# A change to a kernel

A Trainium2 kernel in raw Bass. Each change is traced through the code before it is run; then its result is given, and at the end why.

## The inputs

From the reference program:

~~~python
kernel_name = 'mk_lm_tower_d1_tok_ids768_r4_43e9fb'
~~~

The reference program's inputs, by name, type and shape:

~~~text
x: int32 [64, 128]
L0_tok_weight: float32 [50257, 192]
L0_attn_gate1: float32 []
L0_attn_in_proj_w: float32 [1030, 192]
L0_attn_conv_w: float32 [640, 4]
L0_attn_conv_b: float32 [640]
L0_attn_dt_bias: float32 [6]
L0_attn_A_log: float32 [6]
L0_attn_D: float32 [6]
L0_attn_norm_w: float32 [384]
L0_attn_out_proj_w: float32 [192, 384]
L0_ffn_Wsc: float32 [192, 4]
L0_ffn_bsc: float32 [4]
L0_ffn_W1c: float32 [4, 192, 768]
L0_ffn_b1c: float32 [4, 768]
L0_ffn_W2c: float32 [4, 768, 192]
L0_ffn_b2c: float32 [4, 192]
L0_ffn_Wsu: float32 [192, 4]
L0_ffn_bsu: float32 [4]
L0_ffn_W1u: float32 [4, 192, 768]
L0_ffn_b1u: float32 [4, 768]
L0_ffn_W2u: float32 [4, 768, 192]
L0_ffn_b2u: float32 [4, 192]
~~~

## The kernel

This version passes the check below. Parts that the changes do not touch are left out, as marked.

~~~python
from contextlib import ExitStack
import concourse.bass as bass
from concourse import mybir
F32 = mybir.dt.float32
I32 = mybir.dt.int32
BF16 = mybir.dt.bfloat16
ALU = mybir.AluOpType
ACT = mybir.ActivationFunctionType
AX = mybir.AxisListType
ds = bass.ds
P = 128
SEQS, L = 64, 128
NT = SEQS * L
D = 192
DB = D - P
GS = 4
NG = SEQS // GS
GL = GS * L
INNER, STATE, TAPS, HD = 384, 128, 4, 64
HEADS = INNER // HD
XBC = INNER + 2 * STATE
XT, ZT = XBC // P, INNER // P
PROJ = 2 * INNER + 2 * STATE + HEADS
F = 768
FC = F // P
FH = F // 2
NE = 4
CAP = NT // NE
LIST = NT
NLIST = NE * LIST + P
DUMMY = NT
UT = 4
TL = UT * P
TT = (NT // TL + NE, (NT - CAP) // TL + NE)
TS = NT // TL
BITS = 28
SEARCH = BITS // UT
LISTING = SEARCH + 2
CREDIT = 1
MAGIC = 12582912.0
QMAX, QEPS, LNEPS = 127.0, 1e-8, 1e-5
NO_SLOT = 40000.0
STEPS = dict(quant=4, clip=4, tap=10, dt0=1, soft=12, ssd=4, h1=2, pick1=2, pick2=11, find=6)
def wait(eng, sem, value):
    if not (isinstance(value, int) and value <= 0):
        eng.wait_ge(sem, value)
def wait_apart(eng, sem, value, marks):
    if not (isinstance(value, int) and value <= 0):
        eng.wait_ge(sem, value)
        if not isinstance(value, int):
            eng.sem_inc(marks, 1)
class Chain:
    def __init__(self, eng, sem, turn, steps):
        self.eng, self.sem, self.base, self.steps, self.n = eng, sem, turn * steps, steps, 0
    def __call__(self, ins, marks=None):
        self.n += 1
        ins.then_inc(self.sem, 1)
        if marks is None:
            self.eng.wait_ge(self.sem, self.base + self.n)
        else:
            wait_apart(self.eng, self.sem, self.base + self.n, marks)
    def end(self):
        assert self.n == self.steps, (self.n, self.steps)
def stages(i, u):
    it = 4 * i + u
    return [it - k if not isinstance(it, int) or 0 <= it - k < NG else None for k in range(5)]
def earlier(i, u, k):
    return 2 * i + (u - k) // 2
def pipeline(eng, body):
    for u in range(4):
        body(0, u)
    with eng.Fori(1, NG // 4) as i:
        for u in range(4):
            body(i, u)
    for u in range(4):
        body(NG // 4, u)
def build(nc, A, out):
    with ExitStack() as ctx:
        def sb(name, shape, dt=F32, c=ctx):
            return c.enter_context(nc.sbuf_tensor(name, shape, dt))
        def sem(name):
            return ctx.enter_context(nc.semaphore(name))
        def bank(name):
            return ctx.enter_context(nc.psum_tensor(name, [P, 512], F32))
        hr_dram = nc.dram_tensor("hr_dram", [NT + P, 2 * D], F32, kind="Internal").ap()
        list_c = nc.dram_tensor("list_c", [NLIST, 1], I32, kind="Internal").ap()
        list_u = nc.dram_tensor("list_u", [NLIST, 1], I32, kind="Internal").ap()
        out_rows = out.rearrange("b l c -> (b l) c")
# ... lines 89 to 103 left out
        w1a = sb("w1a", [P, NE * F])
        w1b = sb("w1b", [P, NE * FH])
        w2s = sb("w2s", [P, NE * FC * D])
        b1s, b2s = sb("b1s", [P, NE * FC]), sb("b2s", [P, NE * D])
        turn_of = [sb(f"turn_of{m}", [1, 2, TT[m]], I32) for m in range(2)]
        turns_e = [sb(f"turns_e{m}", [1, 2, NE], I32) for m in range(2)]
        turns_n = [sb(f"turns_n{m}", [1, 1], I32) for m in range(2)]
        lst = sb("lst", [1, 4, NE])
        trow = sb("trow", [1, 4, TT[0]])
        slot_u = sb("slot_u", [P, SEQS], I32)
        iota = sb("iota", [1, TT[0]])
        base_e = sb("base_e", [1, NE])
        a = ctx.enter_context(ExitStack())
        win_a, win_b = sb("win_a", [P, PROJ], c=a), sb("win_b", [DB, PROJ], c=a)
# ... lines 118 to 156 left out
        w1a_u = sb("w1a_u", [P, NE * F])
        w1b_u = sb("w1b_u", [P, NE * FH])
        w2s_u = sb("w2s_u", [P, NE * FC * D])
# ... lines 160 to 167 left out
        ids = sb("ids", [P, UT, 1], I32)
        xg = sb("xg", [P, UT, 2 * D])
        og = sb("og", [P, UT, D])
        fx_a, fx_b = sb("fx_a", [P, 2, P]), sb("fx_b", [P, 2, P])
        NC = NE * SEQS + NE
        cnt_a, cnt_b, ones_b, lt_b = (sb(n, [P, w], BF16) for n, w in (("cnt_a", NC), ("cnt_b", NC), ("ones_b", P), ("lt_b", P)))
        ht = sb("ht", [P, 2, F])
# ... lines 175 to 177 left out
        hid, outp = ((mm0, mm1), (sg0, sg1)), (cx, yb)
        DTC, SQC, RTC, PFC, OUTC = 0, 32, 64, 96, 128
# ... lines 180 to 204 left out
        marks_dve, marks_pe, marks_pool, marks_act, marks_sp = (
            sem(f"marks_{n}") for n in ("dve", "pe", "pool", "act", "sp"))
# ... lines 207 to 210 left out
        n_w = 16 * (5 + NE)
        def of_both(name):
            return [sem(f"{name}{m}") for m in range(2)]
        f_t, f_x, f_m1, f_ge, f_m2, f_r, f_o = (of_both(n) for n in (
            "tile_transposed", "tile_x", "tile_hidden_product", "tile_gelu", "tile_out_product", "tile_rest", "tile_out"))
        f_id, f_g, f_s = ([[sem(f"{n}{m}_{u}") for u in range(UT)] for m in range(2)]
                          for n in ("tile_ids", "tile_gathered", "tile_scattered"))
        s_first = sem("first_mixture_done")
        def turn(i, body):
            for u in range(UT):
                body(i, u, i * UT + u)
        def turns(eng, m, body, start=1):
            n = 1 + eng.value_load(turns_n[m][0:1, 0:1], min_val=0, max_val=TT[m] - 1)
            with eng.Fori(start, TT[m]) as i:
                with eng.If(i < n):
                    turn(i, body)
            return n
        def load_experts(eng, to, names, done):
            w1a_, w1b_, w2_, b1_, b2_ = to
            w1, w2, b1, b2 = (A[n] for n in names)
            eng.dma_start(w1a_[:, :].rearrange("p (e f) -> p e f", e=NE), w1[:, 0:P, :].rearrange("e p f -> p e f")).then_inc(done, 16)
            for n in range(2):
                eng.dma_start(w1b_[n * DB:(n + 1) * DB, :].rearrange("p (e f) -> p e f", e=NE),
                              w1[:, P:D, n * FH:(n + 1) * FH].rearrange("e p f -> p e f")).then_inc(done, 16)
            eng.dma_start(b1_[:, :], b1).then_inc(done, 16)
            for e in range(NE):
                eng.dma_start(w2_[:, e * FC * D:(e + 1) * FC * D].rearrange("p (c n) -> p c n", c=FC),
                             w2[e].rearrange("(c p) n -> p c n", p=P)).then_inc(done, 16)
            eng.dma_start(b2_[:, :], b2).then_inc(done, 16)
        def experts_sp(sp, m):
            sp.wait_ge(s_tab, m + 1)
            if m == 0:
                sp.wait_ge(s_fill, 48)
                for p in range(2):
                    sp.wait_ge(s_sc[p], 64 * (NG // 2))
            else:
                for p in range(2):
                    sp.wait_ge(s_su[p], 64 * (NG // 2))
                sp.wait_ge(s_first, 1)
            lists = (list_c, list_u)[m]
            def body(i, u, t):
                row = sp.value_load(turn_of[m][0:1, 0, ds(i, 1)], min_val=0, max_val=NLIST - TL)
                wait_apart(sp, f_s[m][u], 16 * i, marks_sp)
                sp.dma_start(ids[:, u, :], lists[ds(row + u * P, P), :]).then_inc(f_id[m][u], 16)
            turn(0, body)
            turns(sp, m, body)
        @block.sync
        def _(sp):
            for dst_, src in (
                (xids[:, 0:SEQS], A["x_t"]), (win_a[:, :], A["w_in"][0:P, :]), (win_b[:, :], A["w_in"][P:D, :]),
# ... lines 261 to 267 left out
            ):
                sp.dma_start(dst_, src).then_inc(s_wa, 16)
            sp.wait_ge(s_const, 1)
            for lst_ in (list_c, list_u):
                sp.dma_start(lst_.rearrange("(p n) o -> p (n o)", p=P), fill[:, :]).then_inc(s_fill, 16)
            sp.dma_start(hr_dram[NT:NT + P, :], zrow[:, :]).then_inc(s_fill, 16)
            load_experts(sp, (w1a, w1b, w2s, b1s, b2s), ("w1c", "w2c", "b1c", "b2c"), s_wc)
            def body(i, u):
                g = stages(i, u)[3]
                if g is not None:
                    sp.wait_ge(s_xn2, g + 1)
                    sp.dma_start(hr_by_seq[:, ds(GS * g, GS), :], hr[:, (u + 1) % 2, :, :]).then_inc(s_st[(u + 1) % 2], 16)
            pipeline(sp, body)
            experts_sp(sp, 0)
            experts_sp(sp, 1)
        @block.gpsimd
        def _(pool):
            chain = [0]
            def link(ins):
                chain[0] += 1
                ins.then_inc(c_pool, 1)
                pool.wait_ge(c_pool, chain[0])
# ... lines 290 to 307 left out
            def gather(g, u):
                p = u % 2
                wait_apart(pool, s_ve, g - 1, marks_pool)
                nc.gpsimd.tensor_copy(gidx[:, p, :], xids[:, ds(GS * g, GS)]).then_inc(s_idx, 1)
                wait_apart(pool, s_idx, g + 1, marks_pool)
                for j in range(GS):
                    nc.gpsimd.indirect_dma_start(
                        out=gath[:, p, j, :], out_offset=None, in_=A["table"][:, :],
                        in_offset=bass.IndirectOffsetOnAxis(ap=gidx[:, p, j:j + 1], axis=0)).then_inc(s_gath[p], 16)
            def body(i, u):
                g1, g2, g3, g4, g5 = stages(i, u)
                def seg_left(g, p, j):
                    wait_apart(pool, s_dt, g + 1, marks_pool)
                    wait_apart(pool, s_sg, GS * g + j - 1, marks_pool)
                    nc.gpsimd.tensor_tensor(seg_l[:, j % 2, :, :], le[:, :].unsqueeze(1).broadcast_to([P, HEADS, P]),
                                            dta[:, p, j, :].unsqueeze(2).broadcast_to([P, HEADS, P]),
                                            ALU.mult).then_inc(s_sl, 1)
                def gate_y(j):
                    if g3 is None:
                        return
                    p, js = u % 2, slice(j * L, (j + 1) * L)
                    if j == 0:
                        wait_apart(pool, s_z, g3 + 1, marks_pool)
                        wait_apart(pool, s_zc, ZT * (g3 + 1), marks_pool)
                    wait_apart(pool, s_yd, GS * g3 + j + 1, marks_pool)
                    nc.gpsimd.tensor_tensor(ybuf[:, p, :, js], ybuf[:, p, :, js], zs[:, p, :, js], ALU.mult).then_inc(s_y2, 1)
# ... lines 334 to 341 left out
                if g4 is not None:
                    wait_apart(pool, s_ms, g4 + 1, marks_pool)
                    nc.gpsimd.tensor_tensor(rs[:, :], ms[:, :], neghalf[:, :], ALU.pow).then_inc(s_rs, 1)
                if g3 is not None:
                    seg_left(g3, u % 2, 3)
                if g1 is not None:
                    wait_apart(pool, s_ve, g1 + 1, marks_pool)
                    nc.gpsimd.tensor_tensor(rstd1[:, u % 2, :], ve1[:, u % 2, :], neghalf[:, :], ALU.pow).then_inc(s_rstd, 1)
                    wait_apart(pool, s_rstd, g1 + 1, marks_pool)
                    wait_apart(pool, s_tr1, 2 * g1, marks_pool)
                    for j in range(GS):
                        last = nc.gpsimd.tensor_scalar(xn[:, j, :], h0[:, j, :], mv1[:, j, 0:1],
# ... lines 354 to 358 left out
                if g1 is not None:
                    wait_apart(pool, s_xn, g1 + 1, marks_pool)
                    wait_apart(pool, s_h1, 2 * (g1 - 3), marks_pool)
                    nc.gpsimd.tensor_tensor(hx[:, u % 4, :, :], h0[:, :, :], xn[:, :, :], ALU.add).then_inc(s_hx, 1)
                if g2 is not None:
                    seg_left(g2, (u + 1) % 2, 0)
                gate_y(2)
                if g4 is not None:
                    wait_apart(pool, s_ve2, g4 + 1, marks_pool)
                    nc.gpsimd.tensor_tensor(rstd2[:, :], ve2[:, :], neghalf[:, :], ALU.pow).then_inc(s_rstd2, 1)
                    wait_apart(pool, s_rstd2, g4 + 1, marks_pool)
                    nc.gpsimd.tensor_tensor(nm2[:, :], mv2[:, :, 0], rstd2[:, :], ALU.mult).then_inc(s_nm2, 1)
                    wait_apart(pool, s_nm2, g4 + 1, marks_pool)
                    nc.gpsimd.tensor_scalar(nm2[:, :], nm2[:, :], -1.0, 1.0, ALU.mult, ALU.mult).then_inc(s_nr2, 1)
                gate_y(3)
                if g2 is not None:
                    seg_left(g2, (u + 1) % 2, 1)
                if g5 is not None:
                    p = u % 2
                    wait_apart(pool, s_dest, CREDIT + g5 + 1, marks_pool)
                    for j in range(GS):
                        nc.gpsimd.indirect_dma_start(
                            out=list_c[:, :], out_offset=bass.IndirectOffsetOnAxis(ap=desti[:, p, j:j + 1], axis=0),
                            in_=toki[:, p, j:j + 1], in_offset=None).then_inc(s_sc[p], 16)
                if g5 is not None:
                    wait_apart(pool, s_sc[u % 2], 64 * (earlier(i, u, 4) + 1), marks_pool)
                    pool.sem_inc(s_scd, 1)
            gather(0, 0)
            wait_apart(pool, s_fill, 48, marks_pool)
            pipeline(pool, body)
            def list_dropped(i, p):
                wait_apart(pool, s_su[p], 64 * i, marks_pool)
                g = 2 * i + p
                nc.gpsimd.tensor_copy(slot4[:, p, :], slot_u[:, ds(GS * g, GS)])
                nc.gpsimd.tensor_copy(tok4[:, p, :], tok[:, ds(GS * g, GS)]).then_inc(s_s4, 1)
                wait_apart(pool, s_s4, g + 1, marks_pool)
                for j in range(GS):
                    nc.gpsimd.indirect_dma_start(
                        out=list_u[:, :], out_offset=bass.IndirectOffsetOnAxis(ap=slot4[:, p, j:j + 1], axis=0),
                        in_=tok4[:, p, j:j + 1], in_offset=None,
                        bounds_check=NE * LIST - 1, oob_is_err=False).then_inc(s_su[p], 16)
            def experts(m):
                def gather_tile(i, u, t):
                    wait_apart(pool, f_id[m][u], 16 * (i + 1), marks_pool)
                    nc.gpsimd.indirect_dma_start(
                        out=xg[:, u, :], out_offset=None, in_=hr_dram[:, :],
                        in_offset=bass.IndirectOffsetOnAxis(ap=ids[:, u, :], axis=0)).then_inc(f_g[m][u], 16)
                    if m == 1:
                        nc.gpsimd.indirect_dma_start(
                            out=og[:, u, :], out_offset=None, in_=out_rows,
                            in_offset=bass.IndirectOffsetOnAxis(ap=ids[:, u, :], axis=0),
                            bounds_check=NT - 1, oob_is_err=False).then_inc(f_g[m][u], 16)
                def scatter_tile(u, t):
                    wait_apart(pool, f_o[m], t + 1, marks_pool)
                    nc.gpsimd.indirect_dma_start(
                        out=out_rows, out_offset=bass.IndirectOffsetOnAxis(ap=ids[:, u, :], axis=0),
                        in_=osb[:, u, :], in_offset=None, bounds_check=NT - 1, oob_is_err=False).then_inc(f_s[m][u], 16)
                def body(i, u, t):
                    gather_tile(i, u, t)
                    if not (isinstance(t, int) and t < 2):
                        scatter_tile((u - 2) % UT, t - 2)
                def listing_turn(i):
                    for u in range(UT):
                        body(i, u, i * UT + u)
                        if u % 2:
                            list_dropped(i - LISTING, u // 2)
                turn(0, body)
                if m == 0:
                    with pool.Fori(1, LISTING) as i:
                        turn(i, body)
                    wait_apart(pool, s_slot, 1, marks_pool)
                    listing_turn(LISTING)
                    with pool.Fori(LISTING + 1, TS) as i:
                        listing_turn(i)
                    n = turns(pool, m, body, TS)
                    for g in range(TS - LISTING, NG // 2):
                        for p in range(2):
                            list_dropped(g, p)
                else:
                    n = turns(pool, m, body)
                for u in (UT - 2, UT - 1):
                    scatter_tile(u, (n - 1) * UT + u)
                for u in range(UT):
                    wait_apart(pool, f_s[m][u], 16 * n, marks_pool)
            for p in range(2):
                wait_apart(pool, s_st[p], CREDIT + 16 * (NG // 2), marks_pool)
            experts(0)
            pool.sem_inc(s_first, 1)
# ... lines 447 to 449 left out
        def _(act):
# ... lines 451 to 455 left out
                def decays(j):
                    if g3 is None:
                        return
                    act.wait_ge(s_sg, GS * g3 + j + 1)
                    wait(act, s_m, GS * g3 + j - 1)
                    nc.scalar.activation(dec[:, j % 2, 0:3, :], sg0[:, 0:3 * P].rearrange("p (h s) -> p h s", h=3), ACT.Exp)
                    nc.scalar.activation(dec[:, j % 2, 3:6, :], sg1[:, 0:3 * P].rearrange("p (h s) -> p h s", h=3),
                                         ACT.Exp).then_inc(s_e, 1)
# ... lines 464 to 477 left out
                def silus():
                    if g2 is None:
                        return
                    p = (u + 1) % 2
                    act.wait_ge(s_cv, XT * (g2 + 1))
                    nc.scalar.activation(xbc[:, p, :, :], xbc[:, p, :, :], ACT.Silu).then_inc(s_xbc, 1)
                    act.wait_ge(s_zc, ZT * g2 + 1)
                    nc.scalar.activation(zs[:, p, 0, :], zs[:, p, 0, :], ACT.Silu).then_inc(s_z, 1)
                def from_tp(g, k, half):
                    rows = (P, DB)[half]
                    if g is None:
                        return
                    if k == 2:
                        act.wait_ge(s_tr2, 2 * g + half + 1)
                        wait(act, s_rt, g)
                        nc.scalar.copy((x2t_a, x2t_b)[half][:, :], tp[0:rows, :]).then_inc(s_x2t, 1)
                    else:
                        act.wait_ge(s_tr1, 2 * g + half + 1)
                        wait(act, s_mm, (XT + ZT) * (g - 1))
                        nc.scalar.copy((xt_a, xt_b)[half][:, u % 2, :], tp[0:rows, :]).then_inc(s_xt, 1)
# ... lines 498 to 534 left out
            def experts(m):
                b1_ = (b1s, b1s_u)[m]
                def copy_x(T, u):
                    act.wait_ge(f_t[m], T + 1)
                    wait(act, f_m1[m], T - 1)
                    nc.scalar.copy(fx_a[:, u % 2, :], tp[:, 0:P])
                    for n in range(2):
                        last = nc.scalar.copy(fx_b[n * DB:(n + 1) * DB, u % 2, :], tp[0:DB, P:2 * P])
                    last.then_inc(f_x[m], 1)
                def gelus(T, u, e):
                    wait(act, f_m2[m], T - 1)
                    wait_apart(act, f_m1[m], T + 1, marks_act)
                    for k in range(FC):
                        c = k % 3
                        last = nc.scalar.activation(ht[:, u % 2, k * P:(k + 1) * P], hid[u % 2][k // 3][:, c * P:(c + 1) * P],
                                                    ACT.Gelu, bias=b1_[:, ds(e * FC + k, 1)])
                    last.then_inc(f_ge[m], 1)
                def whole_turn(i):
                    e = act.value_load(turn_of[m][0:1, 1, ds(i, 1)], min_val=0, max_val=NE - 1)
                    copy_x(UT * i, 0)
                    for u in range(UT):
                        if u < UT - 1:
                            copy_x(UT * i + u + 1, u + 1)
                        gelus(UT * i + u, u, e)
                whole_turn(0)
                n = 1 + act.value_load(turns_n[m][0:1, 0:1], min_val=0, max_val=TT[m] - 1)
                with act.Fori(1, TT[m]) as i:
                    with act.If(i < n):
                        whole_turn(i)
            act.wait_ge(s_free, 1)
            load_experts(act, (w1a_u, w1b_u, w2s_u, b1s_u, b2s_u), ("w1u", "w2u", "b1u", "b2u"), s_wu)
            act.wait_ge(s_tab, 1)
# ... lines 567 to 573 left out
        def _(pe):
# ... lines 575 to 578 left out
            def body(i, u):
                g1, g2, g3, g4, g5 = stages(i, u)
                def cap(v):
                    return min(v, NG) if isinstance(v, int) else v
                def seg(j):
                    if g3 is None:
                        return
                    pe.wait_ge(s_sl, GS * g3 + j + 1)
                    wait(pe, s_e, GS * g3 + j)
                    for b, bank_ in enumerate((sg0, sg1)):
                        last = mmul(bank_[:, 0:3 * P], gt[:, :], seg_l[:, j % 2, 3 * b:3 * b + 3, :], start=True, stop=True)
                    last.then_inc(s_sg, 1)
                def cbx(j):
                    if g3 is None:
                        return
                    p, js = u % 2, slice(j * L, (j + 1) * L)
                    pe.wait_ge(s_xbc, g3 + 1)
                    wait(pe, s_xd, GS * g3 + j)
                    mmul(cx[:, 0:P], xbc[:, p, ZT, js], xbc[:, p, ZT + 1, js], start=True, stop=True)
                    for c in range(ZT):
                        last = nc.tensor.transpose(cx[:, (c + 1) * P:(c + 2) * P], xbc[:, p, c, js], ident[:, :])
                    last.then_inc(s_cx, 1)
                def y(j):
                    if g3 is None:
                        return
                    pe.wait_ge(s_m, GS * g3 + j + 1)
                    wait(pe, s_yd, GS * g3 + j)
                    for h in range(HEADS):
                        r = (h % 2) * HD
                        last = mmul(yb[r:r + HD, (h // 2) * P:(h // 2 + 1) * P], xd[:, j % 2, h * HD:(h + 1) * HD],
                                    mix[:, j % 2, h, :], start=True, stop=True)
                    last.then_inc(s_yp, 1)
# ... lines 611 to 651 left out
                def out_product(q):
                    if g4 is None:
                        return
                    wait(pe, s_h1, 2 * g4 + q)
                    if q == 0:
                        pe.wait_ge(s_ms, g4 + 1)
                        wait(pe, s_d, g4)
                    for j in range(2):
                        for c in range(ZT):
                            last = mmul(misc[:, OUTC + j * D:OUTC + (j + 1) * D],
                                        ybuf[:, (u + 1) % 2, c, (2 * q + j) * L:(2 * q + j + 1) * L],
                                        wo[:, c, :], start=(c == 0), stop=(c == ZT - 1))
                    last.then_inc(s_o, 1)
# ... lines 665 to 696 left out
                def prefixes():
                    if g5 is None:
                        return
                    pe.wait_ge(s_oh, CREDIT + g5 + 1)
                    wait(pe, s_dest, CREDIT + g5)
                    wait(pe, s_h1, 2 * cap(g5 + 2))
                    mmul(misc[:, PFC:PFC + GS * NE], lt[:, :], oh[:, :, 0, :], start=True, stop=False)
                    mmul(misc[:, PFC:PFC + GS * NE], ones[:, :], acc[:, 0:GS, :], start=False, stop=True).then_inc(s_pf, 1)
                seg(0)
                dt()
# ... lines 707 to 735 left out
            pe.wait_ge(s_cmp, 1)
            mmul(yb[:, 0:NE], ones[:, :], acc[:, 0, :], start=True, stop=True).then_inc(s_cnt, 1)
            def experts(m):
                w1a_, w1b_, w2_ = ((w1a, w1b, w2s), (w1a_u, w1b_u, w2s_u))[m]
                def transpose_x(i, u, T):
                    pe.wait_ge(f_g[m][u], 16 * (m + 1) * (i + 1))
                    wait(pe, f_x[m], T)
                    nc.tensor.transpose(tp[:, 0:P], xg[:, u, D:D + P], ident[:, :])
                    nc.tensor.transpose(tp[0:DB, P:2 * P], xg[:, u, D + P:2 * D], ident[:, :]).then_inc(f_t[m], 1)
                def hidden_product(T, u, e):
                    pe.wait_ge(f_x[m], T + 1)
                    wait(pe, f_ge[m], T - 1)
                    for c in range(3):
                        for n in range(2):
                            mmul(hid[u % 2][n][:, c * P:(c + 1) * P], w1a_[:, e * F + (3 * n + c) * P:e * F + (3 * n + c + 1) * P],
                                 fx_a[:, u % 2, :], start=True, stop=False)
                        for n in range(2):
                            r = slice(n * DB, (n + 1) * DB)
                            last = mmul(hid[u % 2][n][:, c * P:(c + 1) * P], w1b_[r, e * FH + c * P:e * FH + (c + 1) * P],
                                        fx_b[r, u % 2, :], start=False, stop=True)
                    last.then_inc(f_m1[m], 1)
                def out_product(T, u, e):
                    pe.wait_ge(f_ge[m], T + 1)
                    wait(pe, f_o[m], T - 1)
                    for k in range(FC):
                        last = mmul(outp[u % 2][:, 0:D], ht[:, u % 2, k * P:(k + 1) * P],
                                    w2_[:, (e * FC + k) * D:(e * FC + k + 1) * D], start=(k == 0), stop=(k == FC - 1))
                    last.then_inc(f_m2[m], 1)
                def count(T):
                    pe.wait_ge(s_cmp, T + 2)
                    mmul(misc[:, 0:NC], ones_b[:, :], cnt_a[:, :], start=True, stop=False)
                    mmul(misc[:, 0:NC], lt_b[:, :], cnt_b[:, :], start=False, stop=True).then_inc(s_cnt, 1)
                def whole_turn(i, e):
                    T = UT * i
                    transpose_x(i, 0, T)
                    for u in range(UT):
                        if u < UT - 1:
                            transpose_x(i, u + 1, T + u + 1)
                        hidden_product(T + u, u, e)
                        if u:
                            out_product(T + u - 1, u - 1, e)
                            if m == 0:
                                count(T + u - 1)
                    out_product(T + UT - 1, UT - 1, e)
                    if m == 0:
                        count(T + UT - 1)
                whole_turn(0, 0)
                for e in range(NE):
                    n = pe.value_load(turns_e[m][0:1, 0, e:e + 1], min_val=0, max_val=TT[m])
                    first = 0 if e == 0 else 1 + pe.value_load(turns_e[m][0:1, 1, e:e + 1], min_val=0, max_val=TT[m])
                    with pe.Fori(1 if e == 0 else 0, NT // TL if m == 0 else TT[1] - NE) as i:
                        with pe.If(i < n):
                            whole_turn(i + first, e)
            pe.wait_ge(s_wc, n_w)
            pe.wait_ge(s_keys, 1)
            experts(0)
# ... lines 792 to 796 left out
        def _(dve):
# ... lines 798 to 800 left out
            def link(ins):
                n_setup[0] += 1
                ins.then_inc(c_setup, 1)
                dve.wait_ge(c_setup, n_setup[0])
# ... lines 805 to 812 left out
            def norm_stats(x, st, mv, ve, link):
                for j in range(GS):
                    last = v.bn_stats(st[:, j, :], x(j))
                link(last, marks_dve)
                for j in range(GS):
                    last = v.bn_aggr(mv[:, j, :], st[:, j, :])
                link(last)
                return ts(ve, mv[:, :, 1], LNEPS, None, ALU.add)
            def quantise(g, u, turn_):
                p, link = u % 2, Chain(dve, ch["quant"], g, STEPS["quant"])
                dve.wait_ge(s_gath[p], 64 * (turn_ + 1))
                link(v.tensor_reduce(q1[:, 0, :], gath[:, p, :, :], AX.X, ALU.max, apply_absolute_value=True))
                link(ts(q1[:, 1, :], q1[:, 0, :], 1.0 / QMAX, QEPS, ALU.mult, ALU.max))
                link(v.reciprocal(q1[:, 2, :], q1[:, 1, :]))
                wait(dve, s_hx, g)
                for j in range(GS):
                    last = ts(h0[:, j, :], gath[:, p, j, :], q1[:, 2, j:j + 1], MAGIC, ALU.mult, ALU.add)
                link(last)
                link.end()
            quantise(0, 0, 0)
            def body(i, u):
# ... lines 834 to 839 left out
                def clip():
                    if g1 is None:
                        return
                    p, link = u % 2, chains["clip"]
                    link(ts(h0[:, :, :], h0[:, :, :], MAGIC, QMAX, ALU.subtract, ALU.min))
                    for j in range(GS):
                        last = ts(h0[:, j, :], h0[:, j, :], -QMAX, q1[:, 1, j:j + 1], ALU.max, ALU.mult)
                    link(last)
                    norm_stats(lambda j: h0[:, j, :], st1, mv1, ve1[:, p, :], link).then_inc(s_ve, 1)
                    link.end()
                def steps_abs():
                    if g2 is None:
                        return
                    p, link = (u + 1) % 2, chains["dt0"]
                    dve.wait_ge(s_dtp, g2 + 1)
                    link(tt(dtr[:, p, :, :], misc[:, DTC:DTC + GS * HEADS].rearrange("p (j h) -> p j h", j=GS),
                            dtb[:, :].unsqueeze(1).broadcast_to([P, GS, HEADS]), ALU.add))
                    link.end()
                    x_ = dtr[:, p, :, :].rearrange("p j h -> p (j h)")
                    stt(out=dab[:, p, :, :].rearrange("p j h -> p (j h)"), in0=x_, scalar=-1.0, in1=x_,
                        op0=ALU.mult, op1=ALU.max).then_inc(s_dab, 1)
                def steps_softplus():
# ... lines 862 to 865 left out
                    U, DTR, DTS = flat(dtu[:, p, :, :]), flat(dtr[:, p, :, :]), flat(dts[:, p, :, :])
# ... lines 867 to 911 left out
                def y(j):
                    if g3 is None:
                        return
                    p, js = u % 2, slice(j * L, (j + 1) * L)
                    if j == 0:
                        wait(dve, s_o, 2 * (g3 - 1))
                    dve.wait_ge(s_yp, GS * g3 + j + 1)
                    for c in range(ZT):
                        last = stt(out=ybuf[:, p, c, js], in0=xbc[:, p, c, js], scalar=dskip[:, c:c + 1],
                                   in1=yb[:, c * P:(c + 1) * P], op0=ALU.mult, op1=ALU.add)
                    last.then_inc(s_yd, 1)
                def mean_square():
                    if g4 is None:
                        return
                    dve.wait_ge(s_ssq, g4 + 1)
                    ts(ms[:, :], misc[:, SQC:SQC + GS], 1.0 / INNER, LNEPS, ALU.mult, ALU.add).then_inc(s_ms, 1)
# ... lines 928 to 941 left out
                def stats2():
                    if g4 is None:
                        return
                    dve.wait_ge(s_h1, 2 * g4 + 2)
                    norm_stats(lambda j: hr[:, (u + 1) % 2, j, 0:D], st2, mv2, ve2[:, :], chains["h1"]).then_inc(s_ve2, 1)
                    chains["h1"].end()
# ... lines 948 to 980 left out
                def places():
# ... lines 982 to 991 left out
                    v.tensor_copy(desti[:, p, :], dest[:, :])
                    v.tensor_copy(toki[:, p, :], tok[:, ds(GS * g5, GS)]).then_inc(s_dest, 1)
                steps_abs()
                conv(0)
# ... lines 996 to 1023 left out
            def link(ins):
                nf[0] += 1
                ins.then_inc(c_find, 1)
                dve.wait_ge(c_find, nf[0])
# ... lines 1028 to 1031 left out
            def turn_table(m, counts):
                link(tt(lst[:, 0, :], counts, base_e[:, :], ALU.subtract))
                link(ts(lst[:, 1, :], lst[:, 0, :], float(TL - 1), 1.0 / TL, ALU.add, ALU.mult))
                link(ts(lst[:, 1, :], lst[:, 1, :], 0.5 - 0.5 / TL, MAGIC, ALU.subtract, ALU.add))
                link(ts(lst[:, 1, :], lst[:, 1, :], MAGIC, None, ALU.subtract))
                link(ts(lst[:, 1, 0:1], lst[:, 1, 0:1], 1.0, None, ALU.max))
                link(v.tensor_copy(lst[:, 2, 0:1], lst[:, 1, 0:1]))
                for e in range(1, NE):
                    link(tt(lst[:, 2, e:e + 1], lst[:, 2, e - 1:e], lst[:, 1, e:e + 1], ALU.add))
                link(ts(lst[:, 3, :], lst[:, 1, :], -float(TL), float(LIST), ALU.mult, ALU.add))
                r = trow[:, :, 0:TT[m]]
                link(ts(r[:, 1, :], r[:, 0, :], float(TL), None, ALU.mult))
                link(v.memset(r[:, 2, :], 0.0))
                for e in range(NE - 1):
                    link(ts(r[:, 3, :], r[:, 0, :], lst[:, 2, e:e + 1], None, ALU.is_ge))
                    tt(r[:, 2, :], r[:, 2, :], r[:, 3, :], ALU.add)
                    link(stt(out=r[:, 1, :], in0=r[:, 3, :], scalar=lst[:, 3, e:e + 1], in1=r[:, 1, :],
                             op0=ALU.mult, op1=ALU.add))
                v.tensor_copy(turn_of[m][:, 0, :], r[:, 1, :])
                v.tensor_copy(turn_of[m][:, 1, :], r[:, 2, :])
                v.tensor_copy(turns_e[m][:, 0, :], lst[:, 1, :])
                stt(out=turns_e[m][:, 1, :], in0=lst[:, 2, :], scalar=-1.0, in1=lst[:, 1, :], op0=ALU.add, op1=ALU.subtract)
                ts(turns_n[m][:, :], lst[:, 2, NE - 1:NE], -1.0, None, ALU.add).then_inc(s_tab, 1)
            turn_table(0, yb[0:1, 0:NE])
            for p in range(2):
# ... lines 1057 to 1078 left out
            def search(t):
                link = Chain(dve, ch["find"], t, STEPS["find"])
                dve.wait_ge(s_cnt, t + 2)
                link(v.tensor_reduce(tot[:, :], counts, AX.X, ALU.add))
                link(ts(tot[:, :], tot[:, :], float(CAP), None, ALU.is_ge))
                link(tt(tot[:, :], tot[:, :], step[:, :], ALU.mult))
                link(tt(thr[:, :], thr[:, :], tot[:, :], ALU.add))
                link(ts(step[:, :], step[:, :], 0.5, None, ALU.mult))
                link(tt(cand[:, :], thr[:, :], step[:, :], ALU.add))
                link.end()
                tt(cnt(cnt_a), key[:, :, :], eb(cand), ALU.is_ge).then_inc(s_cmp, 1)
            def above():
                dve.wait_ge(s_cnt, BITS + 2)
                tt(cmp_[:, :, :], key[:, :, :], eb(thr), ALU.is_gt)
                link(tt(eqk[:, :, :], key[:, :, :], eb(thr), ALU.is_equal))
                v.tensor_copy(cnt(cnt_a), cmp_[:, :, :]).then_inc(s_cmp, 1)
            def at_threshold():
                dve.wait_ge(s_cnt, BITS + 3)
                link(v.tensor_reduce(tot[:, :], counts, AX.X, ALU.add))
                link(ts(need[:, :], tot[:, :], -1.0, float(CAP), ALU.mult, ALU.add))
                for e in range(NE):
                    last = v.tensor_tensor_scan(out=scn[:, e, :], data0=eqk[:, e, :], data1=zero[:, :], initial=0.0,
                                                op0=ALU.add, op1=ALU.add)
                link(last)
                v.tensor_copy(cnt(cnt_b), eqk[:, :, :])
                tt(cnt(cnt_a), scn[:, :, :], eqk[:, :, :], ALU.subtract).then_inc(s_cmp, 1)
            def dropped():
                dve.wait_ge(s_cnt, BITS + 4)
# ... lines 1107 to 1118 left out
                v.tensor_copy(cnt(cnt_b), cmp_[:, :, :])
                tt(cnt(cnt_a), scn[:, :, :], cmp_[:, :, :], ALU.subtract).then_inc(s_cmp, 1)
            def slots():
                dve.wait_ge(s_cnt, BITS + 5)
                link(tt(tmp[:, :, :], counts, cmp_[:, :, :], ALU.mult))
                link(v.tensor_reduce(slotf[:, :], tmp[:, :, :].rearrange("p e b -> p b e"), AX.X, ALU.add))
                link(ts(drop[:, :], drop[:, :], -NO_SLOT, NO_SLOT, ALU.mult, ALU.add))
                link(tt(slotf[:, :], slotf[:, :], drop[:, :], ALU.add))
                v.tensor_copy(slot_u[:, :], slotf[:, :]).then_inc(s_slot, 1)
                turn_table(1, misc[0:1, NE * SEQS:NC])
                dve.sem_inc(s_cmp, 1)
            def experts(m):
                b2_ = (b2s, b2s_u)[m]
                def body(i, u, t):
                    rest = xg[:, u, 0:D] if m == 0 else og[:, u, :]
                    e = dve.value_load(turn_of[m][0:1, 1, ds(i, 1)], min_val=0, max_val=NE - 1)
                    dve.wait_ge(f_g[m][u], 16 * (m + 1) * (i + 1))
                    tt(osb[:, u, :], rest, b2_[:, ds(e * D, D)], ALU.add).then_inc(f_r[m], 1)
                    dve.wait_ge(f_r[m], t + 1)
                    dve.wait_ge(f_m2[m], t + 1)
                    tt(osb[:, u, :], outp[u % 2][:, 0:D], osb[:, u, :], ALU.add).then_inc(f_o[m], 1)
                def searching(i, u, t):
                    body(i, u, t)
                    search(t)
                def ranking(i, u, t):
                    body(i, u, t)
                    (above, at_threshold, dropped, slots)[u]()
                def passing(i, u, t):
                    body(i, u, t)
                    dve.sem_inc(s_cmp, 1)
                if m == 0:
                    turn(0, searching)
                    with dve.Fori(1, SEARCH) as i:
                        turn(i, searching)
                    turn(SEARCH, ranking)
                    turns(dve, m, passing, SEARCH + 1)
                else:
                    turn(0, body)
                    turns(dve, m, body)
# ... lines 1158 to 1163 left out
_INS = ["x_t", "table", "w_in", "conv_w", "conv_b", "dt_bias", "a_log", "d_skip", "norm_w", "gate", "w_out",
        "w_route", "b_route", "w4", "iota", "base_e", "w1c", "w2c", "b1c", "b2c", "w1u", "w2u", "b1u", "b2u"]
def kernel(x, L0_tok_weight, L0_attn_gate1, L0_attn_in_proj_w, L0_attn_conv_w, L0_attn_conv_b, L0_attn_dt_bias,
# ... lines 1167 to 1171 left out
    def rows(v):
        return np.broadcast_to(np.asarray(v).reshape(1, -1), (P, np.asarray(v).size))
    def by_part(b):
        return np.asarray(b).reshape(NE * FC, P).T
    a = {
# ... lines 1177 to 1180 left out
        "w_route": np.concatenate([L0_ffn_Wsc, L0_ffn_Wsu], axis=1),
        "b_route": rows(np.concatenate([L0_ffn_bsc, L0_ffn_bsu])),
        "w4": np.broadcast_to(np.arange(NE, 0, -1, dtype=np.float32), (P, NE)),
        "iota": np.arange(TT[0], dtype=np.float32).reshape(1, TT[0]),
        "base_e": (np.arange(NE) * LIST).astype(np.float32).reshape(1, NE),
        "w1c": L0_ffn_W1c, "w2c": L0_ffn_W2c, "b1c": by_part(L0_ffn_b1c), "b2c": rows(L0_ffn_b2c),
        "w1u": L0_ffn_W1u, "w2u": L0_ffn_W2u, "b1u": by_part(L0_ffn_b1u), "b2u": rows(L0_ffn_b2u),
# ... lines 1188 to 1190 left out
    for name in _INS:
        arrays[f"in_{name}_dram"] = np.ascontiguousarray(a[name])
        args[name] = nc.dram_tensor(f"in_{name}_dram", arrays[f"in_{name}_dram"].shape,
                                    mybir.dt.from_np(arrays[f"in_{name}_dram"].dtype), kind="ExternalInput").ap()
    out = nc.dram_tensor("out_0_dram", (SEQS, L, D), F32, kind="ExternalOutput").ap()
# ... lines 1196 to 1199 left out
~~~

## The check

Each version is built for the chip and then run in the instruction-level simulator with its race detector on. The run must end, and the outputs must be finite and agree with the reference within bounds. A version can fail by a data race, a semaphore race, a deadlock, NaN or inf, wrong values, a read of memory that it has not written, or a refusal by the build. The simulator fills memory that was never written with NaN and refuses most reads of bytes that still belong to an earlier tile.

## Change 1, to the kernel above

~~~diff
--- before.py
+++ after.py
@@ -105,13 +105,12 @@
         w1b = sb("w1b", [P, NE * FH])
         w2s = sb("w2s", [P, NE * FC * D])
         b1s, b2s = sb("b1s", [P, NE * FC]), sb("b2s", [P, NE * D])
-        turn_of = [sb(f"turn_of{m}", [1, 2, TT[m]], I32) for m in range(2)]
-        turns_e = [sb(f"turns_e{m}", [1, 2, NE], I32) for m in range(2)]
+        turn_of = [sb(f"turn_of{m}", [1, 2, TT[m] + 1], I32) for m in range(2)]
         turns_n = [sb(f"turns_n{m}", [1, 1], I32) for m in range(2)]
         lst = sb("lst", [1, 4, NE])
-        trow = sb("trow", [1, 4, TT[0]])
+        trow = sb("trow", [1, 4, TT[0] + 1])
         slot_u = sb("slot_u", [P, SEQS], I32)
-        iota = sb("iota", [1, TT[0]])
+        iota = sb("iota", [1, TT[0] + 1])
         base_e = sb("base_e", [1, NE])
         a = ctx.enter_context(ExitStack())
         win_a, win_b = sb("win_a", [P, PROJ], c=a), sb("win_b", [DB, PROJ], c=a)
@@ -168,6 +167,8 @@
         ids = sb("ids", [P, UT, 1], I32)
         xg = sb("xg", [P, UT, 2 * D])
         og = sb("og", [P, UT, D])
+        w1a_t, w1b_t = sb("w1a_t", [P, F]), sb("w1b_t", [P, FH])
+        ids_s = sb("ids_s", [P, UT, 1], I32)
         fx_a, fx_b = sb("fx_a", [P, 2, P]), sb("fx_b", [P, 2, P])
         NC = NE * SEQS + NE
         cnt_a, cnt_b, ones_b, lt_b = (sb(n, [P, w], BF16) for n, w in (("cnt_a", NC), ("cnt_b", NC), ("ones_b", P), ("lt_b", P)))
@@ -211,7 +212,8 @@
         n_w = 16 * (5 + NE)
         def of_both(name):
             return [sem(f"{name}{m}") for m in range(2)]
-        f_t, f_x, f_m1, f_ge, f_m2, f_r, f_o = (of_both(n) for n in (
+        f_w, f_c, f_t, f_x, f_m1, f_ge, f_m2, f_r, f_o = (of_both(n) for n in (
+            "turn_weights", "tile_ids_copied",
             "tile_transposed", "tile_x", "tile_hidden_product", "tile_gelu", "tile_out_product", "tile_rest", "tile_out"))
         f_id, f_g, f_s = ([[sem(f"{n}{m}_{u}") for u in range(UT)] for m in range(2)]
                           for n in ("tile_ids", "tile_gathered", "tile_scattered"))
@@ -250,7 +252,7 @@
             lists = (list_c, list_u)[m]
             def body(i, u, t):
                 row = sp.value_load(turn_of[m][0:1, 0, ds(i, 1)], min_val=0, max_val=NLIST - TL)
-                wait_apart(sp, f_s[m][u], 16 * i, marks_sp)
+                wait_apart(sp, f_c[m], UT * (i - 1) + u + 1, marks_sp)
                 sp.dma_start(ids[:, u, :], lists[ds(row + u * P, P), :]).then_inc(f_id[m][u], 16)
             turn(0, body)
             turns(sp, m, body)
@@ -400,6 +402,8 @@
             def experts(m):
                 def gather_tile(i, u, t):
                     wait_apart(pool, f_id[m][u], 16 * (i + 1), marks_pool)
+                    wait_apart(pool, f_r[m], t - UT + 1, marks_pool)
+                    wait_apart(pool, f_t[m], t - UT + 1, marks_pool)
                     nc.gpsimd.indirect_dma_start(
                         out=xg[:, u, :], out_offset=None, in_=hr_dram[:, :],
                         in_offset=bass.IndirectOffsetOnAxis(ap=ids[:, u, :], axis=0)).then_inc(f_g[m][u], 16)
@@ -411,12 +415,15 @@
                 def scatter_tile(u, t):
                     wait_apart(pool, f_o[m], t + 1, marks_pool)
                     nc.gpsimd.indirect_dma_start(
-                        out=out_rows, out_offset=bass.IndirectOffsetOnAxis(ap=ids[:, u, :], axis=0),
+                        out=out_rows, out_offset=bass.IndirectOffsetOnAxis(ap=ids_s[:, u, :], axis=0),
                         in_=osb[:, u, :], in_offset=None, bounds_check=NT - 1, oob_is_err=False).then_inc(f_s[m][u], 16)
                 def body(i, u, t):
                     gather_tile(i, u, t)
-                    if not (isinstance(t, int) and t < 2):
-                        scatter_tile((u - 2) % UT, t - 2)
+                    if not (isinstance(t, int) and t < 3):
+                        scatter_tile((u + 1) % UT, t - 3)
+                    wait_apart(pool, f_s[m][u], 16 * i, marks_pool)
+                    wait_apart(pool, f_g[m][u], 16 * (m + 1) * (i + 1), marks_pool)
+                    nc.gpsimd.tensor_copy(ids_s[:, u, :], ids[:, u, :]).then_inc(f_c[m], 1)
                 def listing_turn(i):
                     for u in range(UT):
                         body(i, u, i * UT + u)
@@ -436,7 +443,8 @@
                             list_dropped(g, p)
                 else:
                     n = turns(pool, m, body)
-                for u in (UT - 2, UT - 1):
+                for u in range(1, UT):
+                    wait_apart(pool, f_c[m], (n - 1) * UT + u + 1, marks_pool)
                     scatter_tile(u, (n - 1) * UT + u)
                 for u in range(UT):
                     wait_apart(pool, f_s[m][u], 16 * n, marks_pool)
@@ -549,18 +557,16 @@
                         last = nc.scalar.activation(ht[:, u % 2, k * P:(k + 1) * P], hid[u % 2][k // 3][:, c * P:(c + 1) * P],
                                                     ACT.Gelu, bias=b1_[:, ds(e * FC + k, 1)])
                     last.then_inc(f_ge[m], 1)
-                def whole_turn(i):
-                    e = act.value_load(turn_of[m][0:1, 1, ds(i, 1)], min_val=0, max_val=NE - 1)
-                    copy_x(UT * i, 0)
-                    for u in range(UT):
-                        if u < UT - 1:
-                            copy_x(UT * i + u + 1, u + 1)
-                        gelus(UT * i + u, u, e)
-                whole_turn(0)
-                n = 1 + act.value_load(turns_n[m][0:1, 0:1], min_val=0, max_val=TT[m] - 1)
-                with act.Fori(1, TT[m]) as i:
-                    with act.If(i < n):
-                        whole_turn(i)
+                def body(i, u, t):
+                    if not (isinstance(t, int) and t == 0):
+                        e = act.value_load(turn_of[m][0:1, 1, ds(i if u else i - 1, 1)], min_val=0, max_val=NE - 1)
+                    copy_x(t, u)
+                    if not (isinstance(t, int) and t == 0):
+                        gelus(t - 1, (u - 1) % UT, e)
+                turn(0, body)
+                n = turns(act, m, body)
+                e = act.value_load(turn_of[m][0:1, 1, ds(n - 1, 1)], min_val=0, max_val=NE - 1)
+                gelus(UT * n - 1, UT - 1, e)
             act.wait_ge(s_free, 1)
             load_experts(act, (w1a_u, w1b_u, w2s_u, b1s_u, b2s_u), ("w1u", "w2u", "b1u", "b2u"), s_wu)
             act.wait_ge(s_tab, 1)
@@ -736,56 +742,51 @@
             pe.wait_ge(s_cmp, 1)
             mmul(yb[:, 0:NE], ones[:, :], acc[:, 0, :], start=True, stop=True).then_inc(s_cnt, 1)
             def experts(m):
-                w1a_, w1b_, w2_ = ((w1a, w1b, w2s), (w1a_u, w1b_u, w2s_u))[m]
+                w2_ = (w2s, w2s_u)[m]
                 def transpose_x(i, u, T):
                     pe.wait_ge(f_g[m][u], 16 * (m + 1) * (i + 1))
                     wait(pe, f_x[m], T)
                     nc.tensor.transpose(tp[:, 0:P], xg[:, u, D:D + P], ident[:, :])
                     nc.tensor.transpose(tp[0:DB, P:2 * P], xg[:, u, D + P:2 * D], ident[:, :]).then_inc(f_t[m], 1)
-                def hidden_product(T, u, e):
+                def hidden_product(i, u, T):
+                    if u == 0:
+                        pe.wait_ge(f_w[m], i + 1)
                     pe.wait_ge(f_x[m], T + 1)
                     wait(pe, f_ge[m], T - 1)
                     for c in range(3):
                         for n in range(2):
-                            mmul(hid[u % 2][n][:, c * P:(c + 1) * P], w1a_[:, e * F + (3 * n + c) * P:e * F + (3 * n + c + 1) * P],
+                            mmul(hid[u % 2][n][:, c * P:(c + 1) * P], w1a_t[:, (3 * n + c) * P:(3 * n + c + 1) * P],
                                  fx_a[:, u % 2, :], start=True, stop=False)
                         for n in range(2):
                             r = slice(n * DB, (n + 1) * DB)
-                            last = mmul(hid[u % 2][n][:, c * P:(c + 1) * P], w1b_[r, e * FH + c * P:e * FH + (c + 1) * P],
+                            last = mmul(hid[u % 2][n][:, c * P:(c + 1) * P], w1b_t[r, c * P:(c + 1) * P],
                                         fx_b[r, u % 2, :], start=False, stop=True)
                     last.then_inc(f_m1[m], 1)
-                def out_product(T, u, e):
+                def out_product(i, u, T):
+                    e = pe.value_load(turn_of[m][0:1, 1, ds(i, 1)], min_val=0, max_val=NE - 1)
                     pe.wait_ge(f_ge[m], T + 1)
                     wait(pe, f_o[m], T - 1)
                     for k in range(FC):
                         last = mmul(outp[u % 2][:, 0:D], ht[:, u % 2, k * P:(k + 1) * P],
-                                    w2_[:, (e * FC + k) * D:(e * FC + k + 1) * D], start=(k == 0), stop=(k == FC - 1))
+                                    w2_[:, ds(e * (FC * D) + k * D, D)], start=(k == 0), stop=(k == FC - 1))
                     last.then_inc(f_m2[m], 1)
+                    if m == 0:
+                        count(T)
                 def count(T):
                     pe.wait_ge(s_cmp, T + 2)
                     mmul(misc[:, 0:NC], ones_b[:, :], cnt_a[:, :], start=True, stop=False)
                     mmul(misc[:, 0:NC], lt_b[:, :], cnt_b[:, :], start=False, stop=True).then_inc(s_cnt, 1)
-                def whole_turn(i, e):
-                    T = UT * i
-                    transpose_x(i, 0, T)
-                    for u in range(UT):
-                        if u < UT - 1:
-                            transpose_x(i, u + 1, T + u + 1)
-                        hidden_product(T + u, u, e)
-                        if u:
-                            out_product(T + u - 1, u - 1, e)
-                            if m == 0:
-                                count(T + u - 1)
-                    out_product(T + UT - 1, UT - 1, e)
-                    if m == 0:
-                        count(T + UT - 1)
-                whole_turn(0, 0)
-                for e in range(NE):
-                    n = pe.value_load(turns_e[m][0:1, 0, e:e + 1], min_val=0, max_val=TT[m])
-                    first = 0 if e == 0 else 1 + pe.value_load(turns_e[m][0:1, 1, e:e + 1], min_val=0, max_val=TT[m])
-                    with pe.Fori(1 if e == 0 else 0, NT // TL if m == 0 else TT[1] - NE) as i:
-                        with pe.If(i < n):
-                            whole_turn(i + first, e)
+                def body(i, u, t):
+                    transpose_x(i, u, t)
+                    if not (isinstance(t, int) and t < 1):
+                        hidden_product(i if u else i - 1, (u - 1) % UT, t - 1)
+                    if not (isinstance(t, int) and t < 2):
+                        out_product(i if u > 1 else i - 1, (u - 2) % UT, t - 2)
+                turn(0, body)
+                n = turns(pe, m, body)
+                hidden_product(n - 1, UT - 1, UT * n - 1)
+                for u in (UT - 2, UT - 1):
+                    out_product(n - 1, u, UT * (n - 1) + u)
             pe.wait_ge(s_wc, n_w)
             pe.wait_ge(s_keys, 1)
             experts(0)
@@ -1039,7 +1040,7 @@
                 for e in range(1, NE):
                     link(tt(lst[:, 2, e:e + 1], lst[:, 2, e - 1:e], lst[:, 1, e:e + 1], ALU.add))
                 link(ts(lst[:, 3, :], lst[:, 1, :], -float(TL), float(LIST), ALU.mult, ALU.add))
-                r = trow[:, :, 0:TT[m]]
+                r = trow[:, :, 0:TT[m] + 1]
                 link(ts(r[:, 1, :], r[:, 0, :], float(TL), None, ALU.mult))
                 link(v.memset(r[:, 2, :], 0.0))
                 for e in range(NE - 1):
@@ -1049,8 +1050,6 @@
                              op0=ALU.mult, op1=ALU.add))
                 v.tensor_copy(turn_of[m][:, 0, :], r[:, 1, :])
                 v.tensor_copy(turn_of[m][:, 1, :], r[:, 2, :])
-                v.tensor_copy(turns_e[m][:, 0, :], lst[:, 1, :])
-                stt(out=turns_e[m][:, 1, :], in0=lst[:, 2, :], scalar=-1.0, in1=lst[:, 1, :], op0=ALU.add, op1=ALU.subtract)
                 ts(turns_n[m][:, :], lst[:, 2, NE - 1:NE], -1.0, None, ALU.add).then_inc(s_tab, 1)
             turn_table(0, yb[0:1, 0:NE])
             for p in range(2):
@@ -1129,11 +1128,20 @@
                 dve.sem_inc(s_cmp, 1)
             def experts(m):
                 b2_ = (b2s, b2s_u)[m]
+                w1a_, w1b_ = ((w1a, w1b), (w1a_u, w1b_u))[m]
+                def turn_weights(i):
+                    e = dve.value_load(turn_of[m][0:1, 1, ds(i, 1)], min_val=0, max_val=NE - 1)
+                    wait(dve, f_m1[m], UT * i)
+                    v.tensor_copy(w1a_t[:, :], w1a_[:, ds(e * F, F)])
+                    v.tensor_copy(w1b_t[:, :], w1b_[:, ds(e * FH, FH)]).then_inc(f_w[m], 1)
                 def body(i, u, t):
                     rest = xg[:, u, 0:D] if m == 0 else og[:, u, :]
                     e = dve.value_load(turn_of[m][0:1, 1, ds(i, 1)], min_val=0, max_val=NE - 1)
                     dve.wait_ge(f_g[m][u], 16 * (m + 1) * (i + 1))
+                    wait(dve, f_s[m][u], 16 * i)
                     tt(osb[:, u, :], rest, b2_[:, ds(e * D, D)], ALU.add).then_inc(f_r[m], 1)
+                    if u == 2:
+                        turn_weights(i + 1)
                     dve.wait_ge(f_r[m], t + 1)
                     dve.wait_ge(f_m2[m], t + 1)
                     tt(osb[:, u, :], outp[u % 2][:, 0:D], osb[:, u, :], ALU.add).then_inc(f_o[m], 1)
@@ -1146,6 +1154,7 @@
                 def passing(i, u, t):
                     body(i, u, t)
                     dve.sem_inc(s_cmp, 1)
+                turn_weights(0)
                 if m == 0:
                     turn(0, searching)
                     with dve.Fori(1, SEARCH) as i:
@@ -1181,7 +1190,7 @@
         "w_route": np.concatenate([L0_ffn_Wsc, L0_ffn_Wsu], axis=1),
         "b_route": rows(np.concatenate([L0_ffn_bsc, L0_ffn_bsu])),
         "w4": np.broadcast_to(np.arange(NE, 0, -1, dtype=np.float32), (P, NE)),
-        "iota": np.arange(TT[0], dtype=np.float32).reshape(1, TT[0]),
+        "iota": np.arange(TT[0] + 1, dtype=np.float32).reshape(1, TT[0] + 1),
         "base_e": (np.arange(NE) * LIST).astype(np.float32).reshape(1, NE),
         "w1c": L0_ffn_W1c, "w2c": L0_ffn_W2c, "b1c": by_part(L0_ffn_b1c), "b2c": rows(L0_ffn_b2c),
         "w1u": L0_ffn_W1u, "w2u": L0_ffn_W2u, "b1u": by_part(L0_ffn_b1u), "b2u": rows(L0_ffn_b2u),
~~~

### Trace

1. The hunks in order.
- `turn_of`, `trow`, `iota` grow by one column; `turns_e` goes.
- New SBUF tensors `w1a_t` [128,768], `w1b_t` [128,384], `ids_s`.
- New semaphores `f_w`, `f_c`, two of each.
- SP: the reload of `ids[:, u]` waits on `f_c` instead of `f_s`.
- Pool: `gather_tile` waits on `f_r`, `f_t`; scatter reads `ids_s` and lags three tiles; Pool copies `ids` to `ids_s`; the tail waits on `f_c`.
- ACT: the body becomes `copy_x(t)`, then `gelus(t - 1)`.
- PE: the body becomes transpose t, hidden t-1, out t-2; the hidden product reads `w1a_t`, `w1b_t`; `w2_` takes a register offset.
- DVE: `turn_table` widens; `turn_weights` copies one expert's weights; `body` waits on `f_s` and calls `turn_weights(i + 1)` at u == 2.
- Host `iota` grows by one.

2. Space. New bytes per partition: 3072 + 1536 + 16, plus a few words, about 4.6 KiB. The allocations in lines 89 to 103, 118 to 156 and 160 to 167 are left out, so no total can be formed. Four semaphores are added to a count not printed in full.

3. Operands. In `out_product`, `w2_` is the third argument of `mmul`, the moving operand, with `ds(e * (FC * D) + k * D, D)`. The largest end is 3·1152 + 5·192 + 192 = 4608 = NE·FC·D, inside. The Trainium skill does not say whether a register offset is legal there; this stays an open risk of refusal. `w1a_[:, ds(e * F, F)]` ends at 3072 at most, inside. `turn_of` index i + 1 reaches TT[m], covered by the new column, which `turn_table` writes; its expert is a sum of three compares, at most 3.

4. SP and `ids`. Tile t = 4i + u waits `f_c >= t - 3`, the copy of tile t - 4, same slot. That copy follows `f_g[m][u] >= 16 * (m + 1) * (i + 1)`, so the gather that read `ids[:, u]` has completed. For i = 0 the values are -3, -2, -1, 0 and are skipped. Closed within one mixture.

5. Pool and `xg`, `ids_s`. Gather t waits `f_r >= t - 3` and `f_t >= t - 3`, the two readers of tile t - 4. The copy into `ids_s[:, u]` waits `f_s[m][u] >= 16 * i`: scatter of t - 4 was issued in body t - 1, count i. Does scatter of tile T wait for the copy into `ids_s[:, T % 4]`? In the loop it waits only `f_o >= T + 1`. Pool at body T + 3 has waited `f_id` of tile T + 3, whose load waited `f_c >= T`, the copy of T - 1 only. The copy of T, count T + 1, has no wait before scatter T in the loop, while the tail has one. This is a possible race on `ids_s`, first at T = 0 in body 3.

6. Deadlock check on PE, DVE, ACT. DVE body t ends waiting `f_m2 >= t + 1`, given in PE body t + 2, which needs gather t + 2. Pool body t + 2 gathers first, needing `f_r >= t - 1`, met; then scatter t - 1 needs `f_o >= t`, met. `count(T)` waits `s_cmp >= T + 2`; `search(T - 1)` raises it to T + 1 plus the setup increments in left-out lines, and the order out(T), count(T) is unchanged. ACT `copy_x(t)` needs transpose t, then `gelus(t - 1)` needs hidden t - 1, both in PE body t. No cycle here.

7. `f_w`. Hidden of tile 4i runs in PE body 4i + 1 and waits `f_w >= i + 1`. For i = 1: `turn_weights(1)` is issued in DVE body t = 2, which DVE reaches after `f_m2 >= 2`, given in PE body 3. It waits `f_m1 >= 4`, the hidden product of tile 3, in PE body 4. Body 4 needs gather 4: Pool body 3 scatters tile 0 (met), body 4 gathers after `f_r >= 1`. Hidden 3 needs `f_x >= 4` and `f_ge >= 2`, both reachable. Body 4 then runs out(2), waiting `f_o >= 1`, met. So `f_m1 >= 4` arrives and the overwrite of `w1a_t` follows every reader of turn 0. Last turn, i = n - 1: `turn_weights(n)` waits `f_m1 >= 4n`, given by the tail `hidden_product(n - 1, UT - 1, UT * n - 1)`. Before it, PE body 4n - 1 runs out(4n - 3), waiting `f_o >= 4n - 4`, met, and `count(4n - 3)`, whose `s_cmp` came from DVE body 4n - 4. No cycle.

8. Who writes the bytes `turn_weights(0)` reads? For m = 0 it reads `w1a`, `w1b`, written by SP's `load_experts(..., s_wc)`. PE waits `pe.wait_ge(s_wc, n_w)`. DVE already read `b2s` from the same load with only `f_g` before it, so DVE presumably holds its own wait; lines 1158 to 1163 are left out and this is not settled on the page.

9. `turn_weights(0)` and the table. It calls `dve.value_load(turn_of[m]...)`. For m = 0 the table was written by DVE itself in `turn_table(0, ...)`, final increment `s_tab`. The earlier body also loaded `turn_of` first thing in `turn(0, ...)`, so the position relative to the writer is unchanged; the waits between lie in left-out lines.

10. Mixture boundary. `turn_weights(n)` of m = 0 writes `w1a_t` with increment `f_w[0]` to n + 1, which no engine waits on. Then `turn_weights(0)` of m = 1 writes the same `w1a_t`, `w1b_t` on DVE; `wait(dve, f_m1[1], 0)` is skipped. In between, DVE waits on `f_r[0]` for a later DVE instruction: body 4n - 1 increments `f_r` and waits for it, which places DVE after later work on its own FIFO queue. PE readers of turn n - 1 are covered by `f_m1[0] >= 4n`. Low risk.

11. `osb` and `ht`. The DVE write of `osb[:, u]` waits `f_s >= 16 * i`, scatter of t - 4, issued in Pool body t - 1 after `f_o >= t - 3`; met. `gelus(T)` waits `f_m2 >= T - 1`, out T - 2 on the same `ht` half. `copy_x(T)` waits `f_m1 >= T - 1`. PSUM bank `tp` is guarded by `f_x >= T`. These close.

12. Back to step 5. The scatter is a DMA whose index operand `ids_s[:, u]` is written by a Pool compute instruction. The Trainium skill, GPSIMD Engine Reference, warns that consecutive Pool instructions are no barrier between Q7 cores and a wait on the producer's semaphore is needed. The printed `gather` and `list_dropped` each wait on their copy (`s_idx`, `s_s4`) before the indirect DMA. Is there a transitive order for T = 0? Scatter 0 waits `f_o >= 1`: DVE body 0 waited `f_m2 >= 1`, from PE body 2, which waited `f_g[2]`, gather 2, issued after `f_id[2]` (no `f_c` wait at i = 0). The chain passes only through DMAs issued after the copy, not through its completion. Pool never observes `f_c >= 1` before body 4's `f_id` wait. The read of `ids_s[:, 0]` is unordered after its write.

13. Weighing. A refusal for space or for the register-offset matmul operand would come first but no printed line establishes it. No deadlock was found. The missing `f_c` wait before the loop scatter is present on every schedule and is met in Pool body 3 of the first mixture. The forecast is a data race on `ids_s`, unless the detector credits same-engine order across the intervening waits.

Verdict before the run: it fails with a data race (chance of passing: 33 in 100).

### Result

The version failed with a data race.

~~~text
RaceCondition: Single-core race (core 0)
READ(ids_s) without proper synchronization with prior op WRITE(ids_s) which is Pool instruction #490, but this READ is only synchronized with Pool instructions through #480.
Prior Instruction I-1337 :  PL TensorCopy wait:S[tile_gathered0_0]>=16 out=[dt.int32@ids_s_set:[[4, 128], [1, 1]]] in=[dt.int32@ids_set:[[4, 128], [1, 1]]]  update:S[tile_ids_copied0]++1
Current Instruction I-1357 :  PL DMACopy out=[dt.float32@out_0_dram_set:[[192, 8192], [1, 192]]] in=[dt.float32@osb_set:[[768, 128], [1, 192]], dt.int32@ids_s_set:[[4, 128], [1, 1]], R[Pool_val_8191_1355]] queue=qPoolDynamic mode=Copy oob_is_err=False cce_op=AluOpType.bypass single_packet=False ant_dge_precooked=False  update:S[tile_scattered0_0]+=16
~~~

## Trying a fix

Step 5 found this fault. Pool #490 is `tensor_copy` into `ids_s[:, 0]`, raising `tile_ids_copied0`; I-1357 is scatter 0, synchronized with Pool only through #480. `scatter_tile` needs `f_c[m] >= t + 1`; placing it there serves the loop and replaces the tail's separate wait.

~~~diff
--- before.py
+++ after.py
@@ -415,4 +415,5 @@
                 def scatter_tile(u, t):
                     wait_apart(pool, f_o[m], t + 1, marks_pool)
+                    wait_apart(pool, f_c[m], t + 1, marks_pool)
                     nc.gpsimd.indirect_dma_start(
                         out=out_rows, out_offset=bass.IndirectOffsetOnAxis(ap=ids_s[:, u, :], axis=0),
@@ -445,5 +446,4 @@
                     n = turns(pool, m, body)
                 for u in range(1, UT):
-                    wait_apart(pool, f_c[m], (n - 1) * UT + u + 1, marks_pool)
                     scatter_tile(u, (n - 1) * UT + u)
                 for u in range(UT):
~~~

Scatter T now waits for copy T, count T + 1, which Pool issued three bodies earlier, so the wait adds no cycle. The tail keeps the same counts through `scatter_tile`. The version had already been built, which removes the doubts over space and the register offset. Later turns and the mixture boundary have not been run, and left-out lines hold waits for `turn_weights`; a hidden race there is the remaining risk. Chance of passing: 85 in 100.

The patched version passed the check.

The run confirms that the scatter needed a wait on `f_c`; the patched version was not run on a chip. The patch cures the fault and gives up no part of the change. The wait could also stand in `body` before `scatter_tile`, with the tail's own wait kept. Dropping that tail wait was not tested alone. That left-out lines hold waits for `turn_weights` was a guess in the forecast.

## Why change 1 failed

A DMA on Pool's own queue that reads what a Pool instruction wrote must be ordered after that instruction's completion, by a wait that covers that completion or an explicit drain; the message reports that this order is missing. Before the change the scatter read `ids`, written by a DMA and covered by the `f_id` wait in `gather_tile`. The Trainium skill, GPSIMD Engine Reference, states that completion gates only what waits on the semaphore; a chip was not run.

The trace in hindsight. The forecast of a data race on `ids_s` was right. The deciding steps 5 and 12 hold. One figure in step 2 is off: 3072 + 1536 + 16 is 4624 bytes, about 4.5 KiB, not 4.6 KiB. Step 6 is off by one on `s_cmp`: `search(T - 1)` is the T-th search, so it raises the count to T plus the setup increments, not T + 1 plus them; the order it argues for stands. The result settles space (step 2) and the register offset on `w2_` (step 3): the build accepted both. Steps 6, 8 and 9 rested on left-out lines; the patched version leaves those lines unchanged and passes. Step 13's doubt about same-engine order is settled: the detector credits none between the Pool copy and the Pool DMA that reads its output.

To carry over. When a change makes a DMA read a tile, indices or data, that a compute instruction writes, check that every call site of that DMA, loop body as well as tail, is ordered after the write's completion, by a wait that covers it, such as one on its semaphore at that tile's count, or by an explicit drain; sharing the Pool queue does not order them.
